# A change to a kernel

A Trainium2 kernel in raw Bass. Each change is traced through the code before it is run; then its result is given, and at the end why.

## The inputs

The reference program's inputs, by name, type and shape:

~~~text
L0_attn_a_x: float32 [2, 2048, 256]
L0_attn_a_w_qkv: float32 [256, 768]
L0_attn_a_w_out: float32 [256, 256]
L0_attn_a_pos_bias: float32 [44, 16]
L0_attn_a_scale_embed: float32 [44, 16]
L0_attn_a_if_gain: float32 [16]
L0_attn_b_Wqkv: float32 [256, 768]
L0_attn_b_Wo: float32 [256, 256]
L0_ffn_W1: float32 [8, 1024, 256]
L0_ffn_b1: float32 [8, 1024]
L0_ffn_W2: float32 [8, 256, 1024]
L0_ffn_b2: float32 [8, 256]
~~~

## The kernel

This version passes the check below. Parts that the changes do not touch are left out, as marked.

~~~python
from contextlib import ExitStack
from itertools import accumulate
import numpy as np
import concourse.bass as bass
from concourse import mybir
F32 = mybir.dt.float32
F16 = mybir.dt.float16
U32 = mybir.dt.uint32
ALU = mybir.AluOpType
ACT = mybir.ActivationFunctionType
AX_X = mybir.AxisListType.X
P = 128
BATCH, T, C = 2, 2048, 256
H, HD = 16, 16
KC = C // P
CH = 512
NCH = T // CH
TILES = CH // P
# ... lines 19 to 23 left out
GRP, HG = 4, H // 4
SLOT = 32
INTER = 1024
NG = 8
# ... lines 28 to 30 left out
BANKS = [min(BANK_J, J - BANK_J * k) for k in range((J + BANK_J - 1) // BANK_J)]
Q_STACK = [0, 0, 1]
K_STACK = [0, 1, 0]
KROWS = len(Q_STACK) * HD
SROWS = KROWS + PARTS
HALF_ROWS = P // 2
PAIRS = GRP // 2
TOP = 2.0 ** 14
UNIT = 2.0 ** 15
# ... lines 40 to 46 left out
VRING = 12
# ... lines 48 to 60 left out
UNITS = 8
# ... lines 62 to 64 left out
SKEW = P + NEAR - 1
HALF = P // 2
# ... lines 67 to 167 left out
ACT_LAST = [
# ... lines 169 to 177 left out
    (755.562, "last", 0), (763.949, "values", 1), (768.392, "last", 1), (785.972, "rotate", 3), (903.745, "last", 2), (966.596, "last", 3)]
# ... lines 179 to 195 left out
    (501.718, "rest", 0), (502.152, "rest", 1), (521.315, "ahead_rows", 1), (528.639, "rotate", 2),
    (535.93, "rotate", 3), (549.018, "rest", 2), (567.516, "rest", 3)]
ONCE = {"norm": 0, "fold_load": 0, "fold": 0, "fold_out": 0, "gain": 0, "ahead_load": NG - 1, "ahead_q": NG - 1, "ahead": NG - 1, "ahead_rows": NG - 1}
PIECES = 4
FOLD_K = INTER // P // PIECES
FOLD_RING = 4
# ... lines 202 to 207 stand in the diff
    at += [(SLOTS * j + pos, j, what, i) for j in range(NG) for pos, what, i in (last if j == NG - 1 else steps)
           if ONCE.get(what, j) == j]
    return [place[1:] for place in sorted(at, key=lambda place: place[0])]
class Norm:
    def __init__(self, sb, sem, PS, bank, ones, spread, eps, name):
        self.PS, self.bank, self.ones, self.spread, self.eps = PS, bank, ones, spread, eps
# ... lines 214 to 216 left out
        (self.added, self.mean_ps, self.centered, self.squared, self.var_ps, self.sd_ready, self.rs_ready, self.rs_ps,
         self.xn_ready) = (sem(name + n) for n in ("added", "mean_ps", "centered", "squared", "var_ps", "sd_ready",
# ... lines 219 to 226 left out
    def center(self, dve, n, x):
        dve.wait_ge(self.mean_ps, n)
        dve.tensor_tensor(self.xm[:, :, :], x[:, :, :], self.wide(), ALU.subtract).then_inc(self.centered, 1)
# ... lines 230 to 232 left out
    def var(self, pe, n, sq):
        pe.wait_ge(self.squared, n)
        for k in range(KC):
            for q in range(TILES):
                mm = pe.matmul(self.PS[SLOT * q:SLOT * (q + 1), self.bank, 0:P], self.ones[:, 0:SLOT],
                               sq[:, k, q * P:(q + 1) * P], start=(k == 0), stop=(k == KC - 1))
        mm.then_inc(self.var_ps, 1)
# ... lines 240 to 245 left out
    def back(self, pe, n):
        pe.wait_ge(self.rs_ready, n)
        for q in range(TILES):
            mm = pe.matmul(self.PS[:, self.bank, q * P:(q + 1) * P], self.spread[:, q, :], self.rs[:, :],
                           start=True, stop=True)
        mm.then_inc(self.rs_ps, 1)
# ... lines 252 to 265 stand in the diff
    with ExitStack() as ctx:
        sb = lambda n, s, d: ctx.enter_context(nc.sbuf_tensor(n, s, d))
        sem = lambda n: ctx.enter_context(nc.semaphore(n))
        PS = ctx.enter_context(nc.psum_tensor("PSa", [P, 8, CH], F32))
        Q_BANK, SC_BANK, L_BANK, TURN_BANK, TAIL_BANK = (0, 1), 2, 3, (4, 5), (6, 7)
        ones = sb("ones", [P, P], F32)
        spread = sb("spread", [P, TILES, P], F32)
# ... lines 273 to 280 left out
        sj = sb("sj", [P, J, SLOT], F32)
# ... lines 282 to 289 left out
        oT = sb("oT", [P, KC, CH], F32)
        mtc = sb("mtc", [P, KC, C], F32)
        bcc = sb("bcc", [P, KC], F32)
        qparts = sb("qparts", [P, 2, PARTS, CH], F16)
        nrm = sb("nrm", [P, 2], F32)
        bound = sb("bound", [P, 2], F32)
# ... lines 296 to 303 stand in the diff
        q_room = qs[:, 2:, :, :].rearrange("p n a t -> p (n a t)").bitcast(F32)
        kT = q_room[:, 0:4864].rearrange("p (k n) -> p k n", k=KC)
        v64 = q_room[:, 4864:6912].rearrange("p (k c n) -> p k c n", k=TILES, c=KC)
        room = sb("room", [P, 16384], F32)
        rope_a = room[:, 0:512]
        rope_b = room[:, 512:1024]
# ... lines 310 to 312 left out
        v96 = room[:, 9216:11264].rearrange("p (k c n) -> p k c n", k=TILES, c=KC)
# ... lines 314 to 330 left out
        fold_ld = [sem("fold_ld" + str(n)) for n in range(FOLD_RING)]
        bias_ld, piece_used, acc_step, fold_ps, fold_sb, fold_stored, late_ld = (
            sem(n) for n in ("bias_ld", "piece_used", "acc_step", "fold_ps", "fold_sb", "fold_stored", "late_ld"))
        ahead_ld, ahead_ps, ahead_read, nm_step, nmt_ps, nmt_sb, nmt_stored = (
            sem(n) for n in ("ahead_ld", "ahead_ps", "ahead_read", "nm_step", "nmt_ps", "nmt_sb", "nmt_stored"))
        AHEAD_BANKS = (*Q_BANK, SC_BANK)
# ... lines 337 to 339 left out
        first_ld, const_ld, filled, made, cleared = (
            sem(n) for n in ("first_ld", "const_ld", "filled", "made", "cleared"))
        head_ld, k_ps, k_sb, q_ps, q_sb, v_ps, v_sb = (
            sem(n) for n in ("head_ld", "k_ps", "k_sb", "q_ps", "q_sb", "v_ps", "v_sb"))
        v96_ld = [sem("v96_ld0"), sem("v96_ld1")]
        v64_ld = [sem("v64_ld0"), sem("v64_ld1")]
        skew_ld = [sem("skew_ld0"), sem("skew_ld1")]
        prod_d_ready, prod_d_used, prod_p_ready, prod_p_used, sc_sb = (
            sem(n) for n in ("prod_d_ready", "prod_d_used", "prod_p_ready", "prod_p_used", "sc_sb"))
        l_ps, masked, l_max, exp_ready, inverse_ready, attn_ready, gained = (
            sem(n) for n in ("l_ps", "masked", "l_max", "exp_ready", "inverse_ready", "attn_ready", "gained"))
        skew_stored = [sem("skew_stored0"), sem("skew_stored1")]
        far_step, far_ready = sem("far_step"), sem("far_ready")
        turn_ps, turn_sb, pv_ps, o_sb = (sem(n) for n in ("turn_ps", "turn_sb", "pv_ps", "o_sb"))
        tail_ld, angle_ld, y_ps, ffn_ps, x_updated, x_stored = (
            sem(n) for n in ("tail_ld", "angle_ld", "y_ps", "ffn_ps", "x_updated", "x_stored"))
        qkb_ps, qkb_read, rope_sum, rope_high, qparts_ready = (
            sem(n) for n in ("qkb_ps", "qkb_read", "rope_sum", "rope_high", "qparts_ready"))
        nrm_sb, nrm_ps, bound_sb, factor_step, scaled = (
            sem(n) for n in ("nrm_sb", "nrm_ps", "bound_sb", "factor_step", "scaled"))
        qparts_stored = [sem("qparts_stored0"), sem("qparts_stored1")]
        vb_ps, vb_sb, vb_stored = sem("vb_ps"), sem("vb_sb"), sem("vb_stored")
        hn = Norm(sb, sem, PS, Q_BANK[0], ones, spread, eps, "h_")
        tn = Norm(sb, sem, PS, TAIL_BANK[0], ones, spread, eps, "t_")
# ... lines 364 to 370 left out
        def need(eng, s, n):
            if n > 0:
                eng.wait_ge(s, n)
# ... lines 374 to 376 left out
        def _(sp):
# ... lines 378 to 389 left out
            def step(j, what, i):
                w, cols = j * UNITS + i, slice((j + 1) * CH, (j + 2) * CH)
# ... lines 392 to 394 left out
                elif what == "fold_load":
                    g, k = i // PIECES, i % PIECES * FOLD_K
                    r, rows = i % FOLD_RING, slice(k * P, (k + FOLD_K) * P)
                    need(sp, piece_used, i - FOLD_RING + 1)
                    need(sp, acc_step, FOLD_K * (i - FOLD_RING + 1))
                    for w, src in enumerate((I["W1"], I["W2T"])):
                        sp.dma_start(fold_w[:, r, w], src[g, rows, :].rearrange("(k p) n -> p k n", p=P)).then_inc(fold_ld[r], 16)
                    if i == FOLD_RING - 1:
                        late()
                elif what == "ahead_rows":
                    sp.wait_ge(nmt_sb, 1)
                    for t in range(2):
                        rows = slice(HALF_ROWS * t + KROWS, HALF_ROWS * t + SROWS)
                        sp.dma_start(qs[rows, 0, :, :].rearrange("a p c -> a (p c)"), nmt[16 * t:16 * (t + 1), :]).then_inc(nmt_stored, 16)
                        sp.dma_start(ks[rows, 0, :, :].rearrange("a p c -> a (p c)"), I["unit_rows"][:, 0:PAIRS * T]).then_inc(nmt_stored, 16)
                elif what == "load_v96":
# ... lines 411 to 413 left out
                    first = (j * TILES - 1) % VRING
                    n = min(TILES, VRING - first)
                    sp.dma_start(v96[0:96, 0:n, i, :], vr[32:P, first:first + n, heads]).then_inc(v96_ld[i], 16)
                    if n < TILES:
                        sp.dma_start(v96[0:96, n:TILES, i, :], vr[32:P, 0:TILES - n, heads]).then_inc(v96_ld[i], 16)
                    first = j * TILES % VRING
                    sp.dma_start(v96[96:P, :, i, :], vr[0:32, first:first + TILES, heads]).then_inc(v96_ld[i], 16)
                elif what == "load_v64":
# ... lines 422 to 424 left out
                    first = (j * TILES - 1) % VRING
                    n = min(TILES, VRING - first)
                    sp.dma_start(v64[0:HALF, 0:n, i, :], vr[HALF:P, first:first + n, heads]).then_inc(v64_ld[i], 16)
                    if n < TILES:
                        sp.dma_start(v64[0:HALF, n:TILES, i, :], vr[HALF:P, 0:TILES - n, heads]).then_inc(v64_ld[i], 16)
                    first = j * TILES % VRING
                    sp.dma_start(v64[HALF:P, :, i, :], vr[0:HALF, first:first + TILES, heads]).then_inc(v64_ld[i], 16)
# ... lines 432 to 439 left out
                elif what == "skew_in":
# ... lines 441 to 443 left out
                    rows = skew[0:P * 8 * SKEW].rearrange("(t h s) -> t h s", t=P, h=8)
                    for half in range(2):
                        sp.dma_start(own[HALF * half:HALF * (half + 1), w % 2, :, P - WINDOW:],
                                     rows[HALF * half:HALF * (half + 1), :, HALF * half:HALF * half + WINDOW]).then_inc(skew_ld[w % 2], 16)
                elif what == "load_tail":
# ... lines 449 to 452 left out
                    sp.dma_start(xc[:, :, :], I["xT"][:, cols].rearrange("(k p) t -> p k t", p=P)).then_inc(tail_ld, 16)
# ... lines 454 to 456 left out
                elif what == "load_angles":
                    need(sp, qkb_read, 4 * j)
                    sp.dma_start(cosc[:, :], I["cosT"][:, cols]).then_inc(angle_ld, 16)
                    sp.dma_start(sinc[:, :], I["sinT"][:, cols]).then_inc(angle_ld, 16)
                elif what == "store_x":
                    sp.wait_ge(x_updated, 2 * j + 2)
                    sp.dma_start(D["x_d"][:, cols].rearrange("(k p) t -> p k t", p=P), xc[:, :, :]).then_inc(x_stored, 16)
# ... lines 464 to 476 left out
        def _(pool):
# ... lines 478 to 508 left out
            def far_sum(j, i):
# ... lines 510 to 515 left out
                part = fart[:, :, :].rearrange("p (n s) d -> p n s d", s=2)
# ... lines 517 to 524 left out
            def ahead_load(n):
                t, i = n % 2, n // 2
                rows = slice(HALF_ROWS * t + HD * i, HALF_ROWS * t + HD * (i + 1))
                pool.dma_start(ks[rows, 0, :, :], D["k_d"][K_STACK[i], :, t:GRP:2, CH:CH + T]).then_inc(ahead_ld, 16)
            def ahead_q(n):
# ... lines 530 to 535 left out
                rows = slice(HALF_ROWS * t + HD * i, HALF_ROWS * t + HD * (i + 1))
# ... lines 537 to 548 left out
        def _(pe):
            pe.wait_ge(filled, 1)
            pe.wait_ge(first_ld, 32)
            def fold(i):
# ... lines 553 to 555 left out
                for m in range(KC):
                    for k in range(FOLD_K):
                        mm = pe.matmul(PS[:, TAIL_BANK[m], 0:C], fold_w[:, r, 0, k, m * P:(m + 1) * P], fold_w[:, r, 1, k, :],
# ... lines 559 to 566 left out
            def ahead(u):
                x, t, m, kc = ahead_place(u)
                pair, tile = m // TILES, m % TILES
                rows = slice(HALF_ROWS * t, HALF_ROWS * t + KROWS)
# ... lines 571 to 593 left out
            def project(out, weight, x):
                for k in range(KC):
                    mm = pe.matmul(out, weight[:, k, :], x[:, k, :], start=(k == 0), stop=(k == KC - 1))
                return mm
            def project_tokens(bank, weight, x, first):
                for t in range(2):
                    for k in range(KC):
                        mm = pe.matmul(PS[:, bank, t * C:(t + 1) * C], x[:, k, (first + t) * P:(first + t + 1) * P], weight[:, k, :],
                                       start=(k == 0), stop=(k == KC - 1))
                return mm
            def step(j, what, i):
# ... lines 605 to 662 left out
                elif what == "pv":
# ... lines 664 to 667 left out
                    for half in range(2):
                        cols = slice(HALF * half, HALF * (half + 1))
# ... lines 670 to 693 left out
                elif what == "qk":
# ... lines 695 to 700 left out
                    for half in range(2):
                        u = 2 * i + half
                        mm = project(PS[:, qk_banks(j, i)[half], :], wqkv_b[:, :, u * P:(u + 1) * P], tn.xm)
                    mm.then_inc(qkb_ps, 1)
# ... lines 705 to 716 left out
        def _(act):
# ... lines 718 to 731 left out
            def step(j, what, i):
# ... lines 733 to 743 left out
                elif what == "norm":
                    act.wait_ge(nrm_ps, 1)
                    act.activation(bound[:, :], PS[:, L_BANK, 0:2], ACT.Sqrt, scale=float(C * C)).then_inc(bound_sb, 1)
# ... lines 747 to 750 left out
                elif what == "k":
                    act.wait_ge(k_ps, 2 * j + i + 1)
                    col = (j % NCH) * CH + PAD
                    act.copy(kT[:, i, col:col + CH], PS[:, Q_BANK[i], :]).then_inc(k_sb, 1)
                elif what == "q":
                    act.wait_ge(q_ps, 2 * j + i + 1)
                    need(act, prod_p_ready, (j - 1) * N_POOL + (HALF_P, N_POOL)[i])
                    act.copy(qT[:, i, :], PS[:, Q_BANK[i], :]).then_inc(q_sb, 1)
# ... lines 759 to 767 left out
                elif what == "scores":
# ... lines 769 to 771 left out
                    rows = 8 * BANKS[i % 3]
                    act.activation(sc[0:rows, i, :], PS[0:rows, SC_BANK, :], ACT.Identity,
                                   bias=pbias[0:rows, i // 3, i % 3:i % 3 + 1]).then_inc(sc_sb, 1)
# ... lines 775 to 789 left out
                elif what == "pv":
                    act.wait_ge(pv_ps, w + 1)
                    need(act, y_ps, 2 * j)
                    act.copy(oT[:, c, u * P:(u + 1) * P], PS[:, TURN_BANK[1], 0:P]).then_inc(o_sb, 1)
# ... lines 794 to 797 left out
                elif what == "rotate":
                    act.wait_ge(rope_sum, j * 4 + i + 1)
                    act.copy(parts(j, i)[:, 0, :], rope_q[:, i % 2, :]).then_inc(rope_high, 1)
                elif what == "last":
# ... lines 802 to 804 left out
                elif what == "values":
                    need(act, vb_stored, 16 * j)
                    act.wait_ge(vb_ps, 2 * j + i + 1)
                    act.copy(vb[:, 2 * i:2 * i + 2, :, 0:HD],
                             PS[:, TAIL_BANK[i], :].rearrange("p (s h d) -> p s h d", s=2, d=HD)).then_inc(vb_sb, 1)
            for j, what, i in order_of(ACT_STEPS, ACT_LAST):
# ... lines 811 to 813 left out
                elif what != "products":
                    step(j, what, i)
        @block.vector
        def _(dve):
            def products(j, s):
# ... lines 819 to 821 left out
                for m in QUADS[s]:
                    if not ON_POOL[m]:
                        c, bank, r, g = PRODUCTS[m]
                        n = j * N_DVE + RANK[m]
                        need(dve, prod_d_used, n - RING + 1)
                        col = (j % NCH) * CH + PAD - OFFSETS[BANK_J * bank + 4 * g + r]
                        dve.tensor_tensor(prod_d[:, n % RING, :], PS[:, Q_BANK[c], :], kT[:, c, col:col + CH],
                                          ALU.mult).then_inc(prod_d_ready, 1)
            def step(j, what, i):
                w, c = j * UNITS + i, i // 4
                if what == "fold":
# ... lines 833 to 835 left out
                    if i % PIECES == 0:
                        need(dve, fold_ps, g)
                    dve.wait_ge(fold_ld[r], 32 * (i // FOLD_RING + 1))
                    for k in range(FOLD_K):
                        n = i * FOLD_K + k
                        weight = b1s[:, g, n % (PIECES * FOLD_K):n % (PIECES * FOLD_K) + 1]
                        if i % PIECES == 0 and k == 0:
                            dve.tensor_scalar(acc[:, :], fold_w[:, r, 1, k, :], weight, None, ALU.mult).then_inc(acc_step, 1)
                        else:
                            dve.wait_ge(acc_step, n)
                            dve.scalar_tensor_tensor(out=acc[:, :], in0=fold_w[:, r, 1, k, :], scalar=weight, in1=acc[:, :],
                                                     op0=ALU.mult, op1=ALU.add).then_inc(acc_step, 1)
                elif what == "fold_out":
                    dve.wait_ge(fold_ps, i + 1)
                    need(dve, fold_stored, 32 * i)
                    dve.tensor_copy(mt[:, :, :], PS[:, TAIL_BANK[0]:TAIL_BANK[1] + 1, 0:C])
                    dve.tensor_copy(bc[:, :], PS[0:1, TAIL_BANK[0], C:2 * C]).then_inc(fold_sb, 1)
                elif what == "ahead":
# ... lines 854 to 864 stand in the diff
                elif what == "norm":
                    def after(n):
                        dve.wait_ge(factor_step, n)
                    dve.wait_ge(bound_sb, 1)
                    dve.tensor_scalar(bound[:, :], bound[:, :], 2.0 ** -40, 2.0 ** 60, ALU.max, ALU.min).then_inc(factor_step, 1)
                    after(1)
# ... lines 871 to 873 left out
                    dve.tensor_scalar(bound[:, :], bound[:, :], 1.0 / TOP, None, ALU.mult).then_inc(factor_step, 1)
# ... lines 875 to 877 left out
                    dve.tensor_tensor(both[:, :], factor[:, 0:1], factor[:, 1:2], ALU.mult).then_inc(factor_step, 1)
                    after(5)
                    dve.tensor_scalar(both[:, :], both[:, :], HD ** 0.5, None, ALU.mult).then_inc(factor_step, 1)
                    after(6)
                    dve.reciprocal(escale[:, :], both[:, :]).then_inc(factor_step, 1)
                    for m in range(2):
                        columns = wqkv_b[:, :, m * C:(m + 1) * C]
                        dve.tensor_scalar(columns, columns, factor[:, m:m + 1], None, ALU.mult).then_inc(scaled, 1)
                elif what == "h_add":
                    dve.wait_ge(head_ld, 16 * j + 16)
                    need(dve, v_ps, 2 * j)
                    need(dve, q_ps, 2 * j)
# ... lines 890 to 896 left out
                elif what == "soft":
                    dve.wait_ge(l_ps, w + 1)
                    tile = (j % NCH) * TILES + i % 4
# ... lines 900 to 905 left out
                    dve.tensor_reduce(red[:, w % 2, 0, :], logits, AX_X, ALU.max, negate=True).then_inc(l_max, 1)
                elif what == "weights":
# ... lines 908 to 911 left out
                    dve.tensor_tensor(a, a, red[:, w % 2, 2, :].unsqueeze(2).broadcast_to([P, 8, J]), ALU.mult).then_inc(attn_ready, 1)
                elif what == "gain":
                    dve.wait_ge(late_ld, 32)
                    for k in range(KC):
                        dve.tensor_scalar(wo[:, k, :], wo[:, k, :], gain[:, k:k + 1], None, ALU.mult).then_inc(gained, 1)
# ... lines 917 to 920 left out
                elif what == "t_add":
                    dve.wait_ge(x_updated, 2 * j + i + 1)
                    if i == 0:
                        need(dve, qkb_ps, 2 * j)
                        need(dve, vb_ps, 2 * j)
# ... lines 926 to 932 left out
                elif what == "update":
                    dve.wait_ge(ffn_ps, 2 * j + 2)
                    for m in range(KC):
                        last = dve.scalar_tensor_tensor(out=xc[:, m, :], in0=PS[:, TAIL_BANK[m], :], scalar=bcc[:, m:m + 1],
                                                        in1=xc[:, m, :], op0=ALU.add, op1=ALU.add)
                    last.then_inc(x_updated, 1)
                elif what == "rotate":
                    low, high = (PS[:, qk_banks(j, i // 2)[h], :] for h in ((1, 0) if i % 2 else (0, 1)))
                    dve.wait_ge(angle_ld, 32 * j + 32)
                    need(dve, rope_sum, j * 4 + i)
                    dve.wait_ge(qkb_ps, j * 2 + i // 2 + 1)
                    dve.tensor_tensor(rope_a[:, :], low, cosc[:, :], ALU.mult)
                    dve.tensor_tensor(rope_b[:, :], high, sinc[:, :], ALU.mult).then_inc(qkb_read, 1)
# ... lines 946 to 948 left out
                    else:
                        need(dve, qparts_stored[i % 2], j * 32 + 16 * (i // 2))
                    dve.tensor_tensor(rope_q[:, i % 2, :], rope_a[:, :], rope_b[:, :],
                                      ALU.add if i % 2 else ALU.subtract).then_inc(rope_sum, 1)
                elif what == "rest":
                    dve.wait_ge(rope_high, j * 4 + i + 1)
                    dve.tensor_tensor(parts(j, i)[:, 1, :], rope_q[:, i % 2, :], parts(j, i)[:, 0, :],
                                      ALU.subtract).then_inc(qparts_ready, 1)
            for j, what, i in order_of(DVE_STEPS, DVE_LAST, LEAD):
# ... lines 958 to 962 left out
                else:
                    step(j, what, i)
SET_SIZE = (NCH, NCH - 1, 1)
SET = [0] * NCH + [1] * (NCH - 1) + [2]
def final_buffers(nc, ctx, A):
    sb = lambda n, s: ctx.enter_context(nc.sbuf_tensor("f_" + n, s, F32))
    sem = lambda n: ctx.enter_context(nc.semaphore("f_" + n))
    F = {
        "ones": sb("ones", [P, P]),
        "spread": sb("spread", [P, TILES, P]),
        "eps": sb("eps", [P, 1]),
        "wo": sb("wo", [P, KC, C]),
        "ou": sb("ou", [P, CH]),
# ... lines 976 to 982 left out
    rooms = [A["ks"][:, 0:HG - 1, :, :].rearrange("p g a t -> p (g a t)").bitcast(F32),
             A["qs"][:, 0:(HG - 1) * NCH, :, :].rearrange("p n a t -> p (n a t)").bitcast(F32)]
# ... lines 985 to 987 left out
    for c in range(NG):
        first = c // 2 * (weights + inverses)
        place = rooms[c % 2][:, first:first + weights + inverses]
        F["mtc"].append(place[:, 0:weights].rearrange("p (k t) -> p k t", k=KC))
        F["inv"].append(place[:, weights:].rearrange("p (k t) -> p k t", k=KC))
    for n in ("const_ld", "wo_ld", "filled", "x_ld", "inverse_ready", "o_ready", "o_sb", "o_stored"):
        F[n] = sem(n)
    for n in ("total_ld", "o_ld", "inverse_stored", "inverse_ld"):
        F[n] = [sem(n + str(k)) for k in range(len(SET_SIZE))]
# ... lines 997 to 1003 stand in the diff
        sp.dma_start(D["s_d"][y // (HG * NCH), y // NCH % HG, y % NCH, :, j, :],
                     ou[first + HD:first + HD + 1, :].rearrange("p (q t) -> p q t", q=TILES)).then_inc(F["o_stored"], 16)
def load_totals(eng, D, F, c):
    loaded = F["total_ld"][SET[c]]
    for q in range(TILES):
        eng.dma_start(F["total"][c][SLOT * q:SLOT * q + H, :], D["s_d"][c // NCH, :, c % NCH, q]).then_inc(loaded, 16)
# ... lines 1010 to 1018 left out
def invert(dve, F, c):
    dve.wait_ge(F["total_ld"][SET[c]], 16 * TILES * SET_SIZE[SET[c]])
    dve.reciprocal(F["total"][c], F["total"][c]).then_inc(F["inverse_ready"], 1)
def store_inverse(sp, D, F, c):
    sp.wait_ge(F["inverse_ready"], c + 1)
    for q in range(TILES):
        sp.dma_start(D["r_d"][c, :, q * P:(q + 1) * P], F["total"][c][SLOT * q:SLOT * q + H, :]).then_inc(F["inverse_stored"][SET[c]], 16)
def load_inverse(sp, D, F, c):
    sp.wait_ge(F["inverse_stored"][SET[c]], 16 * TILES * SET_SIZE[SET[c]])
# ... lines 1028 to 1030 left out
def divide(dve, F, c):
    dve.wait_ge(F["inverse_ld"][SET[c]], 16 * KC * SET_SIZE[SET[c]])
    dve.wait_ge(F["o_ld"][SET[c]], 16 * HG * SET_SIZE[SET[c]])
    dve.tensor_tensor(F["oT"][c], F["oT"][c], F["inv"][c], ALU.mult).then_inc(F["o_ready"], 1)
def full_attention(nc, I, D, A, F):
    KT = T // P
    NGROUP = BATCH * HG
    ITERS = NGROUP * NCH
    MAXU = MAXIMA * NCH
# ... lines 1040 to 1076 stand in the diff
                        sp.dma_start(qs[half(t, HD * i, HD * (i + 1)), n, :, :],
                                     D["q_d"][Q_STACK[i], :, t:GRP:2, (1 + n) * CH:(2 + n) * CH]).then_inc(q0_ld, 16)
            for t in range(2):
# ... lines 1080 to 1086 stand in the diff
            neg_rows(1)
            for x in range(2, ITERS):
                output(sp, D, F, x - 2)
                neg_rows(x)
            for c in range(NCH):
                store_inverse(sp, D, F, c)
            for c in range(NCH):
                load_inverse(sp, D, F, c)
            output(sp, D, F, ITERS - 2)
# ... lines 1096 to 1100 left out
        def _(pool):
            def load_qk(G):
                b, g = G // HG, G % HG
                for i in range(len(Q_STACK)):
                    for t in range(2):
                        heads = slice(g * GRP + t, (g + 1) * GRP, 2)
                        rows = half(t, HD * i, HD * (i + 1))
                        pool.dma_start(ks[rows, g, :, :], D["k_d"][K_STACK[i], :, heads, b * T + CH:b * T + CH + T]).then_inc(qk_ld, 16)
                        for n in range(NCH):
                            pool.dma_start(qs[rows, g * NCH + n, :, :],
                                           D["q_d"][Q_STACK[i], :, heads, b * T + (1 + n) * CH:b * T + (2 + n) * CH]).then_inc(qk_ld, 16)
                pool.wait_ge(qk_ld, G * QK_LOADS)
                pool.sem_inc(qk_ready, 1)
            def load_v(G, first, last, loaded):
                b, g = G // HG, G % HG
                pool.dma_start(vg[:, first:last, :, :].rearrange("p k j d -> p k (j d)"),
                               D["vb_d"][b * T + CH + first * P:b * T + CH + last * P, g * (GRP * SLOT):(g + 1) * (GRP * SLOT)]
                               .rearrange("(k p) n -> p k n", p=P)).then_inc(loaded, 16)
            V_LOADS = ((0, 8, va_ld), (8, KT - 2, vb_ld), (KT - 2, KT, vc_ld))
            for first, last, loaded in V_LOADS:
                load_v(0, first, last, loaded)
# ... lines 1122 to 1129 left out
            for G in range(NGROUP - 1):
                if G and G + 3 < NGROUP:
                    pool.wait_ge(pv_done, G * (NCH * KT) + 1)
                    load_qk(G + 3)
                for first, last, loaded in V_LOADS:
                    pool.wait_ge(pv_done, G * (NCH * KT) + ((NCH - 1) * KT + last))
                    load_v(G + 1, first, last, loaded)
# ... lines 1137 to 1139 left out
                load_totals(pool, D, F, c)
                load_outputs(pool, D, F, c)
                load_rest(pool, D, F, c)
            load_rest(pool, D, F, NG - 1)
            pool.wait_ge(F["wo_ld"], 16)
            pool.wait_ge(F["const_ld"], 16)
            pool.wait_ge(F["x_ld"], 48 * NG)
# ... lines 1147 to 1153 stand in the diff
                    mm = pe.matmul(ps_m[:, u % 2, t, :], qs[rows, q, pair, tile * P:(tile + 1) * P],
# ... lines 1155 to 1176 stand in the diff
                          start=True, stop=True).then_inc(s_ps, 1)
            def weigh(y, kt, part):
                if part == 0:
                    pe.wait_ge(p_ready, y * SCORES + GRP * (kt + 1))
# ... lines 1181 to 1198 stand in the diff
                y = x if e < MAXU - CARRY else x + 1
                if y < ITERS:
                    max_unit((CARRY + e) % MAXU, x * MAXU + CARRY + e, *place(y))
# ... lines 1202 to 1208 stand in the diff
                    if kt == KT - AHEAD and x + 1 < ITERS:
                        pe.wait_ge(qk_ready, (x + 1) // NCH)
                        if x == 1:
                            pe.wait_ge(q0_ld, 16 * (6 * (NCH - 2) + 2))
# ... lines 1213 to 1221 stand in the diff
                    tile_max(x, PER_TILE * kt + 1)
                    score(x, GRP * kt + 2, q, slot)
# ... lines 1224 to 1231 stand in the diff
                for part in range(2):
                    weigh(ITERS - 1, kt, part)
        @block.scalar
# ... lines 1235 to 1291 stand in the diff
                for c in chunks:
                    divide(dve, F, c)
class LayerNorm:
    def __init__(self, sb, sem, PS, ones, spread, eps):
        self.PS, self.ones, self.spread, self.eps = PS, ones, spread, eps
        self.both = sb("both", [P, CH], F32)
# ... lines 1298 to 1302 left out
        (self.both_ready, self.mean_ps, self.centered, self.squared, self.var_ps, self.sd_ready, self.rs_ready, self.rs_ps,
         self.xn_ready) = (sem(n) for n in ("both_ready", "mean_ps", "centered", "squared", "var_ps", "sd_ready", "rs_ready",
# ... lines 1305 to 1310 left out
    def center(self, dve, n, bank, x):
        dve.wait_ge(self.mean_ps, n)
        for k in range(KC):
            dve.tensor_tensor(self.xm[:, k, :], x[:, k, :], self.PS[:, bank, :], ALU.subtract).then_inc(self.centered, 1)
# ... lines 1315 to 1318 left out
    def var(self, pe, n, bank):
        for k in range(KC):
            pe.wait_ge(self.squared, KC * (n - 1) + k + 1)
            for q in range(TILES):
                mm = pe.matmul(self.PS[SLOT * q:SLOT * (q + 1), bank, 0:P], self.ones[:, 0:SLOT],
                               self.sq[:, k, q * P:(q + 1) * P], start=(k == 0), stop=(k == KC - 1))
        mm.then_inc(self.var_ps, 1)
# ... lines 1326 to 1331 left out
    def back(self, pe, n, bank):
        pe.wait_ge(self.rs_ready, n)
        for q in range(TILES):
            mm = pe.matmul(self.PS[:, bank, q * P:(q + 1) * P], self.spread[:, q, :], self.rs[:, :], start=True, stop=True)
        mm.then_inc(self.rs_ps, 1)
    def normalise(self, dve, n, bank):
        dve.wait_ge(self.rs_ps, n)
        wide = self.PS[:, bank, :].unsqueeze(1).broadcast_to([P, KC, CH])
        dve.tensor_tensor(self.xn[:, :, :], self.xm[:, :, :], wide, ALU.mult).then_inc(self.xn_ready, 1)
def final_stage(nc, I, D, F, out):
    with ExitStack() as ctx:
        sb = lambda n, s, d: ctx.enter_context(nc.sbuf_tensor("f_" + n, s, d))
        sem = lambda n: ctx.enter_context(nc.semaphore("f_" + n))
        PS = ctx.enter_context(nc.psum_tensor("PSf", [P, 8, CH], F32))
        Y_BANK, MEAN_BANK, VAR_BANK, FFN_BANK = (0, 2), 4, 5, 6
        xc, oT, mtc, bcc, wo, o_ready = (F[n] for n in ("xc", "oT", "mtc", "bcc", "wo", "o_ready"))
        y_ps, x_added, ffn_ps, x_updated, stored = (
            sem(n) for n in ("y_ps", "x_added", "ffn_ps", "x_updated", "stored"))
        ln = LayerNorm(sb, sem, PS, F["ones"], F["spread"], F["eps"])
        last = NG - 1
# ... lines 1352 to 1362 left out
        def _(pe):
            def project(c, m):
# ... lines 1365 to 1368 left out
                for k in range(KC):
                    mm = pe.matmul(PS[:, Y_BANK[c % 2] + m, :], wo[:, k, m * P:(m + 1) * P], oT[c][:, k, :],
                                   start=(k == 0), stop=(k == KC - 1))
                mm.then_inc(y_ps, 1)
            def feed(c, m):
# ... lines 1374 to 1377 left out
                for k in range(KC):
                    mm = pe.matmul(PS[:, FFN_BANK + m, :], mtc[c][:, k, m * P:(m + 1) * P], ln.xn[:, k, :],
                                   start=(k == 0), stop=(k == KC - 1))
                mm.then_inc(ffn_ps, 1)
# ... lines 1382 to 1398 left out
        def _(act):
# ... lines 1400 to 1408 left out
            store(last, 0)
            store(last, 1)
        @block.vector
        def _(dve):
# ... lines 1413 to 1425 left out
            for c in range(NG):
# ... lines 1427 to 1430 left out
                if c == 1:
                    invert(dve, F, last)
                if c == 3:
                    divide(dve, F, last)
                ln.inverse(dve, c + 1)
                if c < last:
                    add(c + 1, 0)
                ln.normalise(dve, c + 1, MEAN_BANK)
                if c < last:
                    add(c + 1, 1)
                    add_both(c + 1)
            update(last, 0)
            update(last, 1)
def build(nc, I, out):
    dram = lambda n, s, d: nc.dram_tensor(n, s, d, kind="Internal").ap()
    D = {
# ... lines 1447 to 1449 left out
        "vb_d": dram("vb_d", (CH + BATCH * T, H * SLOT), F32),
# ... lines 1451 to 1453 left out
        "o_d": dram("o_d", (BATCH * HG * NCH, GRP * HD, CH), F32),
        "s_d": dram("s_d", (BATCH, HG, NCH, TILES, GRP, P), F32),
        "r_d": dram("r_d", (NG, H, CH), F32),
        "unit_rows": I["unit_rows"],
    }
    with ExitStack() as ctx:
        sb = lambda n, s, d: ctx.enter_context(nc.sbuf_tensor(n, s, d))
# ... lines 1461 to 1468 stand in the diff
            "identb": sb("identb", [P, P], F16),
            "escale": sb("escale", [P, 1], F32),
        }
        local_stage(nc, I, D, A)
        F = final_buffers(nc, ctx, A)
        full_attention(nc, I, D, A, F)
        final_stage(nc, I, D, F, out)
def constants():
# ... lines 1477 to 1487 left out
    return {
        "cosT": np.concatenate([chunk0] + [cosT] * BATCH, axis=1),
        "sinT": np.concatenate([chunk0] + [sinT] * BATCH, axis=1), "vmask": vmask,
        "unit_rows": np.full((PARTS, HG * PAIRS * T), UNIT, half),
        "ident": np.eye(P, dtype=f), "identb": np.eye(P).astype(half),
        "hmask": (p[:, None] // HD == np.arange(8)[None, :]).astype(f),
        "spread": (p[:, None, None] == (SLOT * np.arange(TILES)[None, :, None] + 8 * (p[None, None, :] // SLOT))).astype(f),
# ... lines 1495 to 1515 left out
    I = {n: nc.dram_tensor("in_" + n, v.shape, mybir.dt.from_np(v.dtype), kind="ExternalInput").ap()
         for n, v in arrays.items()}
# ... lines 1518 to 1521 left out
~~~

## The check

Each version is built for the chip and then run in the instruction-level simulator with its race detector on. The run must end, and the outputs must be finite and agree with the reference within bounds. A version can fail by a data race, a semaphore race, a deadlock, NaN or inf, wrong values, a read of memory that it has not written, or a refusal by the build. The simulator fills memory that was never written with NaN and refuses most reads of bytes that still belong to an earlier tile. The race detector takes semaphore waits and drains, with what follows from them, as order. Queue order serves between TensorE's matmuls and transposes, except in the row-tile case below; on another engine it does not order a compute instruction's write after an earlier compute instruction's read, whatever the distance. It also counts as data races, when nothing orders them, two engines on one PSUM bank and 32-partition quadrant, reads included; two matmuls from different row tiles of one tiling mode into one bank and quadrant; and two Pool instructions in which different Q7 cores both read or both write the same 16 partitions, the cores being counted from each operand's start partition. A wait on an engine's compute instruction covers its earlier compute instructions. Most reads of SBUF or PSUM bytes last written under another tensor's name are refused, padding included.

## Change 1, to the kernel above

~~~diff
--- before.py
+++ after.py
@@ -202,6 +202,7 @@
 AHEAD_Q = GRP * TILES * NCH
 AHEAD_MAX = AHEAD_Q + AHEAD_Q * 6 // 16
 MAXIMA = PAIRS * TILES
+MX_RING = 3
 AHEAD_RUNS = [range(n, n + 2) for n in range(0, AHEAD_MAX, 2)]
 def order_of(steps, last, lead=0):
     at = [(SLOTS * j + s - lead, j, "products", s) for j in range(NG) for s in range(SLOTS)]
@@ -252,14 +253,15 @@
     def normalise(self, dve, n):
         dve.wait_ge(self.rs_ps, n)
         dve.tensor_tensor(self.xm[:, :, :], self.xm[:, :, :], self.wide(), ALU.mult).then_inc(self.xn_ready, 1)
-def negative_maxima(dve, A, mx, step, taken):
+NM_STEPS = 3
+def negative_maxima(dve, A, x, part):
     nm, nmp = A["nm"][:, :].rearrange("p (t m) -> p t m", t=2), A["nmp"]
-    dve.tensor_reduce(nm, mx[:, :, :, :], AX_X, ALU.max, negate=True).then_inc(step, 1)
-    dve.wait_ge(step, taken + 1)
-    dve.tensor_scalar(nmp[:, 0, :, 0, :], nm, 1.0 / UNIT, None, ALU.mult).then_inc(step, 1)
-    dve.wait_ge(step, taken + 2)
-    dve.scalar_tensor_tensor(out=nmp[:, 0, :, 1, :], in0=nm, scalar=1.0 / UNIT, in1=nmp[:, 0, :, 0, :],
-                             op0=ALU.mult, op1=ALU.subtract).then_inc(step, 1)
+    if part == 0:
+        return dve.tensor_reduce(nm, A["mx"][:, x % MX_RING, :, :, :], AX_X, ALU.max, negate=True)
+    if part == 1:
+        return dve.tensor_scalar(nmp[:, 0, :, 0, :], nm, 1.0 / UNIT, None, ALU.mult)
+    return dve.scalar_tensor_tensor(out=nmp[:, 0, :, 1, :], in0=nm, scalar=1.0 / UNIT, in1=nmp[:, 0, :, 0, :],
+                                    op0=ALU.mult, op1=ALU.subtract)
 def head_slots(v):
     return v.rearrange("p (n s d) -> p n s d", s=4, d=HD)[:, :, 0:4:3, :]
 def local_stage(nc, I, D, A):
@@ -296,8 +298,8 @@
         factor = sb("factor", [P, 2], F32)
         both = sb("factors", [P, 1], F32)
         vb = sb("vb", [P, TILES, H, SLOT], F32)
-        ks, qs, mx0, mx1, nm, nmp, nmt, identb, escale = (
-            A[n] for n in ("ks", "qs", "mx0", "mx1", "nm", "nmp", "nmt", "identb", "escale"))
+        ks, qs, mx, nm, nmp, nmt, identb, escale = (
+            A[n] for n in ("ks", "qs", "mx", "nm", "nmp", "nmt", "identb", "escale"))
         fold_room = ks[:, 0, :, :].rearrange("p a t -> p (a t)").bitcast(F32)
         vr = ks[:, 1:HG, :, :].rearrange("p g a t -> p (g a t)").bitcast(F32).rearrange("p (k n) -> p k n", k=VRING)
         qT = qs[:, 0:2, :, :].rearrange("p n a t -> p (n a t)").bitcast(F32).rearrange("p (k n) -> p k n", k=KC)
@@ -854,11 +856,13 @@
                     for u in AHEAD_RUNS[i]:
                         x, t, m, kc = ahead_place(u)
                         dve.wait_ge(ahead_ps, u + 1)
-                        dve.tensor_reduce((mx0, mx1)[x][:, t, m, kc:kc + 1], PS[:, AHEAD_BANKS[u % 3], :],
+                        dve.tensor_reduce(mx[:, x, t, m, kc:kc + 1], PS[:, AHEAD_BANKS[u % 3], :],
                                           AX_X, ALU.max).then_inc(ahead_read, 1)
                 elif what == "ahead_rows" and i == 0:
                     dve.wait_ge(ahead_read, AHEAD_Q)
-                    negative_maxima(dve, A, mx0, nm_step, 0)
+                    for part in range(NM_STEPS):
+                        need(dve, nm_step, part)
+                        negative_maxima(dve, A, 0, part).then_inc(nm_step, 1)
                 elif what == "ahead_rows":
                     dve.wait_ge(nmt_ps, 1)
                     dve.tensor_copy(nmt[:, :], PS[0:PARTS * 16, SC_BANK, 0:P // 2].bitcast(F16)).then_inc(nmt_sb, 1)
@@ -997,7 +1001,7 @@
     return F
 def output(sp, D, F, y):
     ou = F["ou"]
-    sp.wait_ge(F["o_sb"], y + 1)
+    sp.wait_ge(F["o_sb"], 2 * (y + 1))
     for j in range(GRP):
         first = SLOT * j
         sp.dma_start(D["o_d"][y, HD * j:HD * (j + 1), :], ou[first:first + HD, :]).then_inc(F["o_stored"], 16)
@@ -1040,37 +1044,44 @@
     PER_TILE = MAXU // KT
     AHEAD = 6
     CARRY = AHEAD * PER_TILE
-    ROWS_AT = GRP * (KT - AHEAD) + 6
+    FIRST = MAXU + CARRY
+    ROWS_KT = KT - AHEAD + 2
+    ROWS_AT = GRP * ROWS_KT + 2
     SCORES = KT * GRP
+    OPS = SCORES + 1
     SB = 3
     LAG = 2
+    PR_RING = 4
+    OUTPUT_AT = (5, 8)
     QK_LOADS = 16 * 6 * (1 + NCH)
     NEG = 16 * 2
     with ExitStack() as ctx:
         sb = lambda n, s, d: ctx.enter_context(nc.sbuf_tensor(n, s, d))
         sem = lambda n: ctx.enter_context(nc.semaphore(n))
-        ks, qs, mx, nmp, nmt, identb, escale = (A[n] for n in ("ks", "qs", "mx1", "nmp", "nmt", "identb", "escale"))
+        ks, qs, mx, nmp, nmt, identb, escale = (A[n] for n in ("ks", "qs", "mx", "nmp", "nmt", "identb", "escale"))
         ps_s = ctx.enter_context(nc.psum_tensor("ps_s", [P, SB, CH], F32))
         ps_m = ctx.enter_context(nc.psum_tensor("ps_m", [P, 2, 2, CH], F32))
         ps_o = ctx.enter_context(nc.psum_tensor("ps_o", [P, CH], F32))
         vg = sb("vg", [P, KT, GRP, SLOT], F32)
-        pr = sb("pr", [P, 4, GRP, CH], F32)
+        pr = sb("pr", [P, PR_RING, GRP, CH], F32)
         q0_ld = sem("c_q0_ld")
-        (qk_ld, qk_ready, va_ld, vb_ld, vc_ld, s_ps, p_ready, pv_done, m_ps, m_read, nm_step,
-         nmp_ready, nmt_ps, nmt_sb, neg_ld) = (sem("c_" + n) for n in (
-             "qk_ld", "qk_ready", "va_ld", "vb_ld", "vc_ld", "s_ps", "p_ready", "pv_done", "m_ps",
-             "m_read", "nm_step", "nmp_ready", "nmt_ps", "nmt_sb", "neg_ld"))
+        (qk_ld, qk_ready, va_ld, vb_ld, vc_ld, s_ps, p_ready, pv_first, pv_done, m_ps, m_read, nm_step,
+         nmt_ps, nmt_sb, neg_ld) = (sem("c_" + n) for n in (
+             "qk_ld", "qk_ready", "va_ld", "vb_ld", "vc_ld", "s_ps", "p_ready", "pv_first", "pv_done", "m_ps",
+             "m_read", "nm_step", "nmt_ps", "nmt_sb", "neg_ld"))
         ou, o_sb, o_stored = F["ou"], F["o_sb"], F["o_stored"]
         block = ctx.enter_context(nc.Block())
         def unit_place(u):
             return u // (TILES * NCH), u // NCH % TILES, u % NCH
-        def exps_before(op):
-            return op if op <= ROWS_AT else op - 1
+        def place_of(y, n):
+            return OPS * y + (n if n < ROWS_AT or y == ITERS - 1 else n + 1)
+        def scored(op):
+            y, n = op // OPS, op % OPS
+            return SCORES * y + (n + 1 if n < ROWS_AT or y == ITERS - 1 else n)
         def half(t, first, last):
             return slice(HALF_ROWS * t + first, HALF_ROWS * t + last)
         @block.sync
         def _(sp):
-            sp.sem_inc(neg_ld, NEG)
             for n in range(2, NCH):
                 for i in range(len(Q_STACK)):
                     for t in range(2):
@@ -1080,7 +1091,7 @@
                 sp.dma_start(ks[half(t, KROWS, SROWS), 1:HG, :, :].rearrange("a g p c -> a (g p c)"),
                              D["unit_rows"][:, PAIRS * T:]).then_inc(q0_ld, 16)
             def neg_rows(y):
-                sp.wait_ge(nmt_sb, y + 1)
+                sp.wait_ge(nmt_sb, y)
                 for t in range(2):
                     sp.dma_start(qs[half(t, KROWS, SROWS), y % (HG * NCH), :, :].rearrange("a p c -> a (p c)"),
                                  nmt[16 * t:16 * (t + 1), :]).then_inc(neg_ld, 16)
@@ -1147,7 +1158,8 @@
         @block.tensor
         def _(pe):
             def max_unit(u, taken, q, slot):
-                pe.wait_ge(m_read, taken - 1)
+                if taken - FIRST >= 2:
+                    pe.wait_ge(m_read, taken - FIRST - 1)
                 pair, tile, quarter = unit_place(u)
                 for t in range(2):
                     rows = half(t, 0, KROWS)
@@ -1155,22 +1167,18 @@
                                    ks[rows, slot, pair, quarter * CH:(quarter + 1) * CH], start=True, stop=True)
                 mm.then_inc(m_ps, 1)
             def max_rows(x, bank):
-                pe.wait_ge(nmp_ready, x + 1)
+                pe.wait_ge(nm_step, NM_STEPS * x)
                 pe.transpose(ps_s[:, bank, 0:P // 2].bitcast(F16),
                              nmp[:, :, :, :, :].rearrange("p z t a m -> p (z t a m)"), identb[:, :]).then_inc(nmt_ps, 1)
-            def bank_free(x, op):
-                if op < SB:
-                    old = [n for n in range(SCORES + 1 - SB, SCORES + 1) if n % SB == op][0]
-                    if x > 1:
-                        pe.wait_ge(p_ready, (x - 1) * SCORES + (exps_before(old) + 1 - SCORES))
-                elif op - SB == ROWS_AT:
-                    if x < ITERS:
-                        pe.wait_ge(nmt_sb, x + 1)
-                else:
-                    pe.wait_ge(p_ready, (x - 1) * SCORES + (exps_before(op - SB) + 1))
+            def bank_free(op):
+                old = op - SB
+                if old >= 0 and old % OPS == ROWS_AT and old // OPS < ITERS - 1:
+                    pe.wait_ge(nmt_sb, old // OPS + 1)
+                elif old >= 0:
+                    pe.wait_ge(p_ready, scored(old))
             def score(x, n, q, slot):
-                op = n if n < ROWS_AT else n + 1
-                bank_free(x, op)
+                op = place_of(x - 1, n)
+                bank_free(op)
                 kt, j = n // GRP, n % GRP
                 rows = half(j % 2, 0, SROWS)
                 pe.matmul(ps_s[:, op % SB, :], ks[rows, slot, j // 2, kt * P:(kt + 1) * P], qs[rows, q, j // 2, :],
@@ -1181,18 +1189,20 @@
                 group = y // NCH
                 if kt == 0 and part == 0:
                     pe.wait_ge(va_ld, group * 16 + 16)
-                    if y:
-                        pe.wait_ge(o_sb, y)
+                if kt == 0 and y:
+                    pe.wait_ge(o_sb, 2 * y - 1 + part)
                 if kt == 8 and part == 0:
                     pe.wait_ge(vb_ld, group * 16 + 16)
                 if kt == KT - 2 and part == 0:
                     pe.wait_ge(vc_ld, group * 16 + 16)
                 cols = slice(CH // 2 * part, CH // 2 * (part + 1))
                 for j in range(GRP):
-                    mm = pe.matmul(ps_o[SLOT * j:SLOT * (j + 1), cols], vg[:, kt, j, :], pr[:, kt % 4, j, cols],
+                    mm = pe.matmul(ps_o[SLOT * j:SLOT * (j + 1), cols], vg[:, kt, j, :], pr[:, kt % PR_RING, j, cols],
                                    start=(kt == 0 and part == 0), stop=(kt == KT - 1 and part == 1), skip_group_check=True)
                 if part:
                     mm.then_inc(pv_done, 1)
+                elif kt == KT - 1:
+                    mm.then_inc(pv_first, 1)
             def place(y):
                 return y % (HG * NCH), y // NCH % HG
             def tile_max(x, e):
@@ -1202,7 +1212,8 @@
             def iteration(x):
                 y = x - 1
                 q, slot = place(y)
-                pe.wait_ge(neg_ld, x * NEG)
+                if y:
+                    pe.wait_ge(neg_ld, y * NEG)
                 for kt in range(KT):
                     if kt == 0 and x < ITERS:
                         pe.wait_ge(qk_ready, x // NCH)
@@ -1213,9 +1224,10 @@
                     tile_max(x, PER_TILE * kt)
                     score(x, GRP * kt, q, slot)
                     score(x, GRP * kt + 1, q, slot)
-                    if GRP * kt + 2 == ROWS_AT and x < ITERS:
-                        bank_free(x, ROWS_AT)
-                        max_rows(x, ROWS_AT % SB)
+                    if kt == ROWS_KT and x < ITERS:
+                        rows = OPS * y + ROWS_AT
+                        bank_free(rows)
+                        max_rows(x, rows % SB)
                     older = y * KT + kt - LAG
                     if older >= 0:
                         weigh(older // KT, older % KT, 0)
@@ -1224,8 +1236,6 @@
                     score(x, GRP * kt + 3, q, slot)
                     if older >= 0:
                         weigh(older // KT, older % KT, 1)
-            pe.sem_inc(m_ps, MAXU + CARRY)
-            pe.sem_inc(nmt_ps, 1)
             for x in range(1, ITERS + 1):
                 iteration(x)
             for kt in range(KT - LAG, KT):
@@ -1235,57 +1245,51 @@
         def _(act):
             exp_scale = act.alloc_register("exp_scale")
             act.reg_load(exp_scale, escale[0:1, 0:1].bitcast(U32))
-            def take_output(y):
-                act.wait_ge(pv_done, y * KT + KT)
-                if not (isinstance(y, int) and y == 0):
+            def take_output(y, part):
+                cols = slice(CH // 2 * part, CH // 2 * (part + 1))
+                act.wait_ge(pv_done if part else pv_first, (y + 1) * (KT if part else 1))
+                if y and part == 0:
                     act.wait_ge(o_stored, y * (16 * 8))
-                act.copy(ou[:, :], ps_o[:, :]).then_inc(o_sb, 1)
-            def iteration(y, first=False):
+                act.copy(ou[:, cols], ps_o[:, cols]).then_inc(o_sb, 1)
+            for y in range(ITERS):
                 for kt in range(KT):
-                    if not (first and kt < 4):
-                        act.wait_ge(pv_done, y * KT + (kt - 3))
+                    if y * KT + kt >= PR_RING:
+                        act.wait_ge(pv_done, y * KT + kt - PR_RING + 1)
                     for j in range(GRP):
                         n = GRP * kt + j
-                        op = n if n < ROWS_AT else n + 1
-                        act.wait_ge(s_ps, y * SCORES + (n + 1))
-                        act.activation(pr[:, kt % 4, j, :], ps_s[:, op % SB, :], ACT.Exp, scale=exp_scale).then_inc(p_ready, 1)
-                        if n == 5 and not first:
-                            take_output(y - 1)
-            iteration(0, first=True)
-            with act.Fori(1, ITERS) as y:
-                iteration(y)
-            take_output(ITERS - 1)
+                        act.wait_ge(s_ps, y * SCORES + n + 1)
+                        act.activation(pr[:, kt % PR_RING, j, :], ps_s[:, place_of(y, n) % SB, :], ACT.Exp, scale=exp_scale).then_inc(p_ready, 1)
+                        if y and n in OUTPUT_AT:
+                            take_output(y - 1, OUTPUT_AT.index(n))
+            for part in range(2):
+                take_output(ITERS - 1, part)
         @block.vector
         def _(dve):
-            def max_unit(u, taken):
-                dve.wait_ge(m_ps, taken + 1)
+            def max_unit(x, u):
+                done = x * MAXU + u - FIRST
+                dve.wait_ge(m_ps, done + 1)
                 pair, tile, quarter = unit_place(u)
-                dve.tensor_reduce(mx[:, :, pair * TILES + tile, quarter], ps_m[:, u % 2, :, :], AX_X, ALU.max).then_inc(m_read, 1)
-            def max_parts(x):
-                dve.wait_ge(m_read, x * MAXU + MAXU)
-                negative_maxima(dve, A, mx, nm_step, x * 3)
-                dve.wait_ge(nm_step, x * 3 + 3)
-                dve.sem_inc(nmp_ready, 1)
+                dve.tensor_reduce(mx[:, x % MX_RING, :, pair * TILES + tile, quarter], ps_m[:, u % 2, :, :],
+                                  AX_X, ALU.max).then_inc(m_read, 1)
+            def max_parts(x, part):
+                dve.wait_ge(m_read, (x + 1) * MAXU - FIRST)
+                if part:
+                    dve.wait_ge(nm_step, NM_STEPS * (x - 1) + part)
+                negative_maxima(dve, A, x, part).then_inc(nm_step, 1)
             def max_rows(x, bank):
-                dve.wait_ge(nmt_ps, x + 1)
-                dve.wait_ge(neg_ld, x * NEG)
+                dve.wait_ge(nmt_ps, x)
+                if x > 1:
+                    dve.wait_ge(neg_ld, (x - 1) * NEG)
                 dve.tensor_copy(nmt[:, :], ps_s[0:PARTS * 16, bank, 0:P // 2].bitcast(F16)).then_inc(nmt_sb, 1)
-            dve.sem_inc(nmt_sb, 1)
-            dve.sem_inc(nm_step, 3)
-            dve.sem_inc(nmp_ready, 1)
-            dve.sem_inc(m_read, MAXU + CARRY)
-            ROWS_AFTER = MAXU - CARRY + 3
-            def iteration(x, last=False):
-                for e in range(MAXU - CARRY if last else MAXU):
-                    max_unit((CARRY + e) % MAXU, x * MAXU + (CARRY + e))
-                    if CARRY + e == MAXU - 1:
-                        max_parts(x)
-                    if e == (MAXU - CARRY if last else ROWS_AFTER) - 1:
-                        max_rows(x, ROWS_AT % SB)
-            iteration(1)
-            with dve.Fori(2, ITERS - 1) as x:
-                iteration(x)
-            iteration(ITERS - 1, last=True)
+            for x in range(1, ITERS):
+                for e in range(MAXU):
+                    u = CARRY + e
+                    if x + u // MAXU < ITERS:
+                        max_unit(x + u // MAXU, u % MAXU)
+                    if 0 <= u - MAXU < NM_STEPS:
+                        max_parts(x, u - MAXU)
+                    if e == PER_TILE * ROWS_KT:
+                        max_rows(x, (OPS * (x - 1) + ROWS_AT) % SB)
             for chunks in (range(NCH), range(NCH, NG - 1)):
                 for c in chunks:
                     invert(dve, F, c)
@@ -1461,8 +1465,7 @@
         A = {
             "ks": sb("ks", [P, HG, PAIRS, T], F16),
             "qs": sb("qs", [P, HG * NCH, PAIRS, CH], F16),
-            "mx0": sb("mx0", [P, 2, MAXIMA, NCH], F32),
-            "mx1": sb("mx1", [P, 2, MAXIMA, NCH], F32),
+            "mx": sb("mx", [P, MX_RING, 2, MAXIMA, NCH], F32),
             "nm": sb("nm", [P, 2 * MAXIMA], F32),
             "nmp": sb("nmp", [P, 4, 2, PARTS, MAXIMA], F16),
             "nmt": sb("nmt", [PARTS * 2 * MAXIMA, P], F16),
~~~

### Trace

1. Hunks in order.
   - Adds `MX_RING = 3`.
   - `negative_maxima` is split into three parts that return the instruction, reading `A["mx"][:, x % MX_RING]`.
   - The local stage takes `mx` instead of `mx0`/`mx1`. `ahead` writes `mx[:, x, t, m, kc]`, and `ahead_rows` loops over parts with `nm_step`.
   - `output` waits `o_sb` for `2 * (y + 1)`.
   - Constants change: `FIRST`, `ROWS_KT`, `ROWS_AT`, `OPS`, `PR_RING`, `OUTPUT_AT`. Semaphore `nmp_ready` goes and `pv_first` comes. `place_of` and `scored` replace `exps_before`.
   - SP drops its `neg_ld` preset, and `neg_rows` waits `nmt_sb` for y.
   - PE: `max_unit`, `max_rows`, `bank_free`, `score`, `weigh` and the place of the rows are renumbered. Presets of `m_ps` and `nmt_ps` go.
   - ACT: `take_output` works in two column halves, and the loop is unrolled.
   - DVE: the loop is unrolled, `max_parts` is spread over three trips, and its presets go.
   - Allocation: one `mx` with three slots.

2. Numbers. KT=16, ITERS=32, MAXU=8*4=32, PER_TILE=2, CARRY=12, FIRST=44, ROWS_KT=12, ROWS_AT=50, SCORES=64, OPS=65. `AHEAD_MAX` is 64+24=88, so the local stage covers all of x=0 and 24 halves, that is 12 units, of x=1. That matches CARRY. `mx` grows from 512 to 768 bytes per partition, a small growth.

3. Does the maxima handshake still count right without presets? On PE, x=1, e=0 gives `taken`=44 and difference 0, so no wait. Difference 2 waits `m_read` for 1, the reader of the same pair of `ps_m` banks. On DVE, `done = x * MAXU + u - FIRST` gives 0 for the first unit. At x=31, e=19 it is 979, and PE also ends there because `y < ITERS` fails at e=20. The counts agree.

4. Is `mx` overwritten while still read? Part 0 of x reads slot x%3 at e=20. That slot is next written for x+3, at trip x+2, e=20. Between them stands part 1's `dve.wait_ge(nm_step, NM_STEPS * (x - 1) + part)`, which covers part 0. For part 0 reading the last maxima, `m_read >= (x + 1) * MAXU - FIRST` gives 20 at x=1 and 980 at x=31, both reachable.

5. `nm` and `nmp`. Part 0 of x overwrites `nm`, which part 2 of x-1 read at e=22. The `m_read` wait covers units issued at e=23 and later of x-1, so part 2 is covered too. Part 1 overwrites `nmp`, which the PE transpose of x-1 read; DVE passed `dve.wait_ge(nmt_ps, x)` with x-1 in the trip before. PE waits `nm_step` for 3x, exactly the increments through x. Parts 1 and 2 each wait for their predecessor.

6. Does the rows operation hang? PE at kt=12 runs e=24, scores 48 and 49, then the transpose. DVE has run parts at e=20..22, runs unit e=24 and then `max_rows`. PE's e=26 needs `m_read` through e=24, issued before DVE's rows copy. Score 52 has op 53 and old 50, so it waits `nmt_sb` for y+1, which DVE's copy supplies. `neg_rows(y)` waits `nmt_sb` y, and the copy of x waits `neg_ld` for (x-1)*32. At x=31 the parts and rows still run at e=20..24. This closes without a cycle.

7. Banks of `ps_s`. `place_of(0, 50)` is 51 and `place_of(1, 0)` is 65. Op 65 has old 62, and `scored(62)`=62 is the exp of n=61. For y=31 both functions skip the gap: op 65*31+50 has old 65*31+47, needing 31*64+48 exps. ACT reads `place_of(y, n) % SB`, the same bank. Each `ps_s` reuse is covered.

8. `pr`. At y=0, kt=4, ACT waits `pv_done` for 1, the weigh of kt=0. PE has a lag of 2, so at kt=12 it has weighed through 9, enough for ACT's need of 8 at kt=11. No trouble here.

9. Output halves. `ps_o` is `[P, CH]` F32, 2 KiB per partition: one bank, all four quadrants. Both column halves lie in it. At kt=1 of PE trip x=2 the order is scores 4 and 5, then `weigh(0, 15, 0)`, whose last matmul does `mm.then_inc(pv_first, 1)`, then a maximum, scores 6 and 7, and `weigh(0, 15, 1)`, which writes `ps_o[..., 256:512]` and increments `pv_done` to 16.

10. What orders ACT's first copy against `weigh(0, 15, 1)`? After the exp of n=5 for y=1, `take_output(0, 0)` waits `pv_first >= 1` only; `o_stored` is skipped as y is 0. The earlier ACT waits are `pv_done` for 16+1-4+1=14 and `s_ps` for 70, and neither reaches part 1 of tile 15. In the other direction, `weigh(0, 15, 1)` has no `o_sb` wait, as that stands only under `if kt == 0 and y`. Its preceding PE waits concern `p_ready` for scores 6 and 7: op 71 has old 68, which is n=3, and op 72 needs n=4. The maximum waits only on DVE. Nothing before it needs ACT to have passed the copy.

11. So the ACT read of `ps_o[:, 0:256]` and the PE write of `ps_o[32j:32j+32, 256:512]` are unordered, in one bank and the same quadrants. Does the disjointness of columns rescue it? The Trainium skill's PSUM page says two engines colliding on one bank and quadrant raise an error even at disjoint columns. The check counts this as a data race as well.

12. Second half: `take_output(0, 1)` runs after n=8 and waits `pv_done` for 16. PE at kt=2 runs `weigh(1, 0, 0)`, waiting `o_sb` for 2*1-1=1, the first half only, then writes columns 0:256 with `start=True` while ACT may read 256:512. This is the same conflict a second time. The removed whole-bank waits (`pv_done` for `y * KT + KT`, and `o_sb` for y) had separated both.

13. Does either output path hang earlier? `weigh(1, 0, 1)` waits `o_sb` for 2, given after ACT's n=8, whose score PE issued before its weigh. SP's `output(0)` waits 2, and `take_output(1, 0)` waits `o_stored` for 128, eight DMAs of 16. No cycle. At the last y, both parts are taken after the loop; the part 0 copy again can meet PE's part 1 matmuls.

14. Ranking. The arithmetic of maxima, rows, rings and semaphores closes, and no new operand looks illegal. The unordered ACT/PE accesses to the single `ps_o` bank recur for every output, and the first pair is in PE trip x=2. The forecast is a data race reported as a PSUM bank conflict.

Verdict before the run: it fails with a data race (chance of passing: 4 in 100).

### Result

The version failed with a data race.

~~~text
PsumBankConflict: PSUM bank conflict (core 0): PE WRITE(ps_o) and the earlier Activation READ(ps_o) both use PSUM bank 7, partitions 0-31, and nothing orders them: the earlier instruction is Activation instruction #1050 and engine PE is only synchronized with Activation instructions through #1048.
Prior Instruction I-24202 : ACT TensorCopy wait:S[c_pv_first]>=1 out=[dt.float32@f_ou_set:[[512, 128], [1, 256]]] in=[dt.float32@ps_o_set:[[512, 128], [1, 256]]]  update:S[f_o_sb]++1
Current Instruction I-12459 :  PE Matmult out=[dt.float32@ps_o_set+256:[[512, 32], [1, 256]]] in=[dt.float32@pr_set+6400:[[8192, 128], [1, 256]], dt.float32@vg_set+1920:[[2048, 128], [1, 32]]] start_tensor_calc=False stop_tensor_calc=True tile_size=(128, 32) tile_position=(0, 0) 
~~~

## Trying a fix

Steps 9 to 12 found this fault. PE's `Matmult` at `ps_o_set+256` is `weigh(0, 15, 1)`; Activation #1050 is `take_output(0, 0)` on columns 0:256. Bank 7 holds both column halves. A repair must separate quadrants: give each part two heads, 64 partitions, and no spare bank is needed.

~~~diff
--- before.py
+++ after.py
@@ -1196,8 +1196,7 @@
                 if kt == KT - 2 and part == 0:
                     pe.wait_ge(vc_ld, group * 16 + 16)
-                cols = slice(CH // 2 * part, CH // 2 * (part + 1))
-                for j in range(GRP):
-                    mm = pe.matmul(ps_o[SLOT * j:SLOT * (j + 1), cols], vg[:, kt, j, :], pr[:, kt % PR_RING, j, cols],
-                                   start=(kt == 0 and part == 0), stop=(kt == KT - 1 and part == 1), skip_group_check=True)
+                for j in range(GRP // 2 * part, GRP // 2 * (part + 1)):
+                    mm = pe.matmul(ps_o[SLOT * j:SLOT * (j + 1), :], vg[:, kt, j, :], pr[:, kt % PR_RING, j, :],
+                                   start=(kt == 0), stop=(kt == KT - 1), skip_group_check=True)
                 if part:
                     mm.then_inc(pv_done, 1)
@@ -1247,9 +1246,9 @@
             act.reg_load(exp_scale, escale[0:1, 0:1].bitcast(U32))
             def take_output(y, part):
-                cols = slice(CH // 2 * part, CH // 2 * (part + 1))
+                rows = half(part, 0, HALF_ROWS)
                 act.wait_ge(pv_done if part else pv_first, (y + 1) * (KT if part else 1))
                 if y and part == 0:
                     act.wait_ge(o_stored, y * (16 * 8))
-                act.copy(ou[:, cols], ps_o[:, cols]).then_inc(o_sb, 1)
+                act.copy(ou[rows, :], ps_o[rows, :]).then_inc(o_sb, 1)
             for y in range(ITERS):
                 for kt in range(KT):
~~~

Part 0 now owns partitions 0-63 and part 1 owns 64-127, on PE and on ACT alike. `pv_first`, `pv_done` and both `o_sb` waits keep their counts and now guard whole quadrants. Each head's group starts at `kt == 0` in its own quadrant and covers 512 columns, one bank. No wait is added, so no new cycle arises. The remaining risk is a fault in the renumbered rings or row handshake that the early stop hid; the counts appear closed. Chance of passing: 88 in 100.

The patched version passed the check.

The run bears out that the quadrant split removes the conflict from both output hand-overs; it was not run on a chip. The try said that a repair must separate quadrants, but waits that order each part's copy against the other part's matmuls would also be a repair. The patch cures the fault: one part's copy and the other part's matmuls now use different quadrants of bank 7, and they may still overlap. It gives up only the column form of the split. The one pass tests the `weigh` and `take_output` hunks together, so neither is proven alone.

## Why change 1 failed

The deciding rule is that two engines may not use one PSUM bank and quadrant at once. It stands in the check and in the Trainium skill's PSUM page, disjoint columns included. Before the change, PE's wait for `o_sb` and ACT's wait for `pv_done` at `y * KT + KT` each covered the whole bank. A chip would be harmed whenever the accesses overlap: that page gives `PSUM_COLLISION` and mostly wrong data for colliding reads.

The trace in hindsight. Steps 9 to 11 decided it. Step 12's second pair follows from the code, but the run stopped before reaching it. In the patched version that copy reads partitions 64-127 while `weigh(1, 0, 0)` writes partitions 0-63, so the pair no longer shares a quadrant.

The pass also supports steps 3 to 8 on the renumbered handshakes, `mx`, `nm`, `ps_s` and `pr`, whose waits the patch leaves alone. It supports step 13's finding of no cycle as well, since the patched version keeps the split output waits and their counts, and its run ended.

To carry over. When a PSUM evacuation is split into column parts with a semaphore each, check that the writer's matmuls into that bank and quadrant, those of the next output included, are ordered against every partial copy; disjoint columns give no protection, while a split by quadrants does.
